# A change to a kernel

A Trainium2 kernel in raw Bass. Each change is traced through the code before it is run; then its result is given, and at the end why.

## The inputs

The reference program's inputs, by name, type and shape:

~~~text
x: float32 [100000, 128]
src: int32 [25000]
dst: int32 [25000]
edge_attr_50: float32 [25000, 50]
edge_weight: float32 [25000]
L0_gnn_W_n2m: float32 [128, 64]
L0_gnn_W_edge: float32 [50, 64]
L0_gnn_W_q: float32 [64, 64]
L0_gnn_b_q: float32 [64]
L0_gnn_W_k: float32 [64, 64]
L0_gnn_b_k: float32 [64]
L0_gnn_W_v: float32 [64, 64]
L0_gnn_b_v: float32 [64]
L0_gnn_W_e: float32 [64, 64]
L0_gnn_W_skip: float32 [64, 64]
L0_gnn_b_skip: float32 [64]
L0_gnn_W_beta: float32 [192, 1]
L0_gnn_W_m2n: float32 [64, 128]
L1_gnn_w1: float32 [128, 128]
L1_gnn_w2: float32 [128, 128]
L1_gnn_b: float32 [128]
~~~

## The kernel

This version passes the check below. Parts that the changes do not touch are left out, as marked.

~~~python
from contextlib import ExitStack
import concourse.bass as bass
from concourse import mybir
F32 = mybir.dt.float32
BF16 = mybir.dt.bfloat16
I32 = mybir.dt.int32
ALU = mybir.AluOpType
ACT = mybir.ActivationFunctionType
AX_X = mybir.AxisListType.X
P = 128
D = 128
DM = 64
R = 50
H = 4
C = DM // H
NJ = 4
GN = NJ * P
U = 4
EPS = 1e-5
TOP = 88.0
FAR = 1e38
NZ = 3
NP = 1
QSCALE = 1.0 / C ** 0.5
def wait(eng, sem, value):
    if not (isinstance(value, int) and value <= 0):
        eng.wait_ge(sem, value)
def live(k, lag, n):
    return not isinstance(k, int) or 0 <= k - lag < n
def back(k, u, it, lag):
    return k - lag, (u - lag) % U, it + (u - lag) // U
def uses(n, slot):
    return -(-(n - slot) // U)
def run_steps(eng, n, lag, step):
    first, whole = max(1, -(-lag // U)), (n - 1) // U
    for k in range(first * U):
        step(k, k % U, k // U)
    with eng.Fori(first, whole) as it:
        for u in range(U):
            step(it * U + u, u, it)
    for k in range(whole * U, n + lag):
        step(k, k % U, k // U)
def gnn_kernel(nc, x, xT, src, dst, ea, ew, w_n2mT, w_edgeT, w_q, b_q, w_k, b_k, w_v, b_v,
               w_e, w_skip, b_skip, w_beta, w_m2n, w_1, w_2, b_1, out):
    N = x.shape[0]
    E = src.shape[1]
    T = -(-E // (P * U)) * U
    EP = P * T
    G = -(-N // (GN * U)) * U
    assert G == T and G * GN - N < GN and EP - E < T
    VLAST = T - (EP - E)
    T2 = T // 2
    T4 = T // NJ
    h_tab = nc.dram_tensor("h_tab", (N, D), F32, kind="Internal").ap()
    hd_scr = nc.dram_tensor("hd_scr", (T2, P, 2 * D), F32, kind="Internal").ap()
    dst_tab = nc.dram_tensor("dst_s", (EP + 2, 1), I32, kind="Internal").ap()
    ea_s = nc.dram_tensor("ea_s", (EP, R), F32, kind="Internal").ap()
    ea_t = ea_s.rearrange("(p t) r -> p t r", p=P)
    src_tab = nc.dram_tensor("src_s", (E, 1), I32, kind="Internal").ap()
    ew_tab = nc.dram_tensor("ew_s", (E, 1), F32, kind="Internal").ap()
    dst_s, src_s, ew_s = (tab.rearrange("n a -> a n") for tab in (dst_tab, src_tab, ew_tab))
    with ExitStack() as ctx:
        def sb(name, shape, dt=F32):
            return ctx.enter_context(nc.sbuf_tensor(name, shape, dt))
        def sem(name):
            return ctx.enter_context(nc.semaphore(name))
        pt = ctx.enter_context(nc.psum_tensor("pt", [P, 2, 512], F32))
        pk = ctx.enter_context(nc.psum_tensor("pk", [P, 2, 512], F32))
        pd = ctx.enter_context(nc.psum_tensor("pd", [P, 2, NJ, 256], F32))
        pd_bank = pd[:, :, :, :].rearrange("p s (b j) n -> p s b (j n)", b=2)
        big = sb("big", [P, D * T])
        xdT_all = big[:, :].rearrange("p (t n) -> p t n", t=T)
        agg = xdT_all
        val = sb("val", [P, H, C, T])
        alpha = sb("alpha", [P, H, T])
        scan_buf = sb("scan_buf", [P, H * (4 * T + 1)])
        def scan_part(first, n):
            return scan_buf[:, H * first:H * (first + n)].rearrange("p (h t) -> p h t", h=H)
# ... lines 79 to 82 left out
        same = sb("same", [P, T])
# ... lines 84 to 91 left out
        ring_b = sb("ring_b", [P, U, D])
        pair = sb("pair", [P, 2, 2 * D])
# ... lines 94 to 100 left out
        o3 = sb("o3", [P, 2, 2 * DM])
        xg = sb("xg", [P, U, GN])
        xd2T = xg[:, :, 0:2 * D]
        hd2 = xg[:, :, 2 * D:4 * D]
        xgT = scan_buf[:, 0:U * GN].rearrange("p (u n) -> p u n", u=U)
        hpre = sb("hpre", [P, U, GN])
        hout_own = sb("hout", [P, 2, GN])
        hout = [hout_own[:, 0, :], hout_own[:, 1, :],
                scan_buf[:, U * GN:(U + 1) * GN], scan_buf[:, (U + 1) * GN:(U + 2) * GN]]
        idx2 = sb("idx2", [P, U, 2], I32)
        em = sb("em", [P, 2, NJ])
        ep = sb("ep", [P, 2, NJ])
        beta = sb("beta", [P, 2, NJ])
        stats = sb("stats", [P, U, NJ // 2, 2, 3])
        lv = sb("lv", [P, U, NJ // 2, 2])
        rs = sb("rs", [P, U, NJ // 2, 2])
        nb = sb("nb", [P, U, NJ // 2, 2])
        def rs_of(ju, i):
            return rs[:, ju, i // 2, i % 2:i % 2 + 1]
        def nb_of(ju, i):
            return nb[:, ju, i // 2, i % 2:i % 2 + 1]
        def mean_of(ju, i):
            return stats[:, ju, i // 2, i % 2, 1:2]
        ident = sb("ident", [P, P])
# ... lines 125 to 127 left out
        w_sx = sb("w_sx", [P, 2 * D + 1])
        r_o = sb("r_o", [P, 2, 2 * D + 1])
        r_c = sb("r_c", [DM, D + 1])
        ones3 = sb("ones3", [P, P], BF16)
        bias3 = sb("bias3", [P, 3 * D + 1], BF16)
        w1_sb = sb("w1_sb", [P, D])
        w2_sb = sb("w2_sb", [P, D])
        bias_x2 = bias3[:, 0:D + 1].rearrange("p (a n) -> p a n", a=1).to_broadcast([P, 2, D + 1])
        bias_z4 = bias3[:, 2 * D + 1:3 * D + 1].rearrange("p (a n) -> p a n", a=1).to_broadcast([P, NJ, D])
# ... lines 137 to 157 left out
        CH = EP // 8
# ... lines 159 to 174 left out
        S = {n: sem(n) for n in (
# ... lines 176 to 183 left out
            "agg_b2", "run_b2", "t_d2", "hT_d2", "mm_d2", "u_d2", "bn_d2", "lv_d2", "rs_d2", "out_d2", "na_d2",
            "ag_c", "t_c", "tc_c", "mm_c", "u_c", "bn_c", "lv_c", "rs_c", "z_c")}
        ring = {n: [sem(f"{n}{u}") for u in range(U)] for n in (
            "xs_in", "xd_in", "ea_in", "xg_in", "xgT_in", "h_st",
            "xl_in", "hd_st", "h_sc", "hs_in", "hg_in", "z_st", "hd_in", "z_sc")}
        last = T // U * 16
        n0 = N - GN
        def node0(g):
            return n0 if isinstance(g, int) and g == G - 1 else g * GN
        def rows_of(tab, g):
            b = node0(g)
            if isinstance(b, int):
                return tab[b:b + GN, :].rearrange("(p j) f -> p (j f)", j=NJ)
            return tab[bass.ds(b, GN), :].rearrange("(p j) f -> p (j f)", j=NJ)
        def store_group(eng, tab, st, j, ju):
            if isinstance(j, int) and j == G - 1:
                for q in range(U):
                    eng.wait_ge(ring[st][q], last - (16 if q == ju else 0))
            eng.dma_start(rows_of(tab, j), hout[ju]).then_inc(ring[st][ju], 16)
        block = ctx.enter_context(nc.Block())
        @block.sync
        def _(sp):
# ... lines 206 to 256 left out
            sp.wait_ge(S["mv_a"], T)
            sp.wait_ge(S["pre_d1"], G)
            def step_b1(k, u, it):
                if live(k, 0, T2):
                    wait(sp, S["mm_b1"], k - U + 1)
                    sp.dma_start(xd2T[:, u, :], (xdT_all[:, 2 * k:2 * k + 2, :] if isinstance(k, int)
                                 else xdT_all[:, bass.ds(k * 2, 2), :]).rearrange("p a n -> p (a n)"))\
                        .then_inc(ring["xl_in"][u], 16)
                if live(k, 5, T2):
                    j, ju, _ = back(k, u, it, 5)
                    wait(sp, S["h_b1"], j + 1)
                    wait(sp, S["na_b1"], j + 1)
                    sp.dma_start(hd_scr[j, :, :] if isinstance(j, int)
                                 else hd_scr[bass.ds(j, 1), :, :].rearrange("a p n -> (a p) n"),
                                 hd2[:, ju, :]).then_inc(ring["hd_st"][ju], 16)
            run_steps(sp, T2, 5, step_b1)
            def step_b2(k, u, it):
                if live(k, 0, G):
                    wait(sp, S["u_d2"], k - U + 1)
                    sp.dma_start(xg[:, u, :], rows_of(h_tab, k)).then_inc(ring["hg_in"][u], 16)
            for q in range(U):
                sp.wait_ge(ring["h_sc"][q], 32 * uses(T2, q))
                sp.wait_ge(ring["hd_st"][q], 16 * uses(T2, q))
            sp.wait_ge(S["mm_b1"], T2)
            run_steps(sp, G, 0, step_b2)
# ... lines 282 to 294 left out
        def _(gp):
# ... lines 296 to 352 left out
                    gp.tensor_copy(xdT_all[:, j, :], ring_c[:, j % 2, :]).then_inc(S["mv_a"], 1)
# ... lines 354 to 367 left out
            for q in range(U):
                gp.wait_ge(ring["h_st"][q], last)
            for k in range(T2):
                u = k % U
                gp.wait_ge(S["h_b1"], k + 1)
                gp.wait_ge(S["na_b1"], k + 1)
                for i in range(2):
                    gp.indirect_dma_start(out=h_tab[:, :],
                                          out_offset=bass.IndirectOffsetOnAxis(ap=sidx[:, 2 * k + i:2 * k + i + 1], axis=0),
                                          in_=hd2[:, u, i * D:(i + 1) * D], in_offset=None, bounds_check=top_row,
                                          oob_is_err=False).then_inc(ring["h_sc"][u], 16)
            for q in range(U):
                gp.wait_ge(ring["h_sc"][q], 32 * uses(T2, q))
# ... lines 381 to 407 left out
        def _(pe):
# ... lines 409 to 455 left out
            pe.transpose(pt[:, 1, 0:DM + H], cumT[0:DM + H, 0:P], ident[0:DM + H, 0:DM + H]).then_inc(S["sc_pe"], 1)
            pe.wait_ge(S["sc"], 6)
            def step_b1(k, u, it):
                if live(k, 0, T2):
                    wait(pe, S["os_b1"], k + 1)
                    wait(pe, S["oT_b1"], k - 1)
                    pe.transpose(pt[:, u % 2, 0:P], o3[:, u % 2, :], ident[:, :]).then_inc(S["t_b1"], 1)
                if live(k, 1, T2):
                    j, ju, itj = back(k, u, it, 1)
                    wait(pe, ring["xl_in"][ju], 16 * (itj + 1))
                    wait(pe, S["oT_b1"], j + 1)
                    wait(pe, S["pre_b1"], j - 1)
                    for i in range(2):
                        o = pd_bank[:, ju % 2, i, 0:2 * D + 1]
                        pe.matmul(o, ones3[:, :], bias3[:, 0:2 * D + 1], start=True, stop=False)
                        pe.matmul(o, xd2T[:, ju, i * D:(i + 1) * D], w_sx[:, :], start=False, stop=False)
                        mm = pe.matmul(o, ring_b[:, ju % 2, :], r_o[:, i, :], start=False, stop=True)
                    mm.then_inc(S["mm_b1"], 1)
            run_steps(pe, T2, 1, step_b1)
            pe.wait_ge(S["pre_b1"], T2)
            def step_b2(k, u, it):
                if live(k, 0, G):
                    wait(pe, ring["hg_in"][u], 16 * (it + 1))
                    wait(pe, S["hT_d2"], k - 1)
                    for j in range(NJ):
                        mm = pe.transpose(pt[:, u % 2, j * P:(j + 1) * P], xg[:, u, j * D:(j + 1) * D], ident[:, :])
                    mm.then_inc(S["t_d2"], 1)
                if live(k, 1, G):
                    g, gu, _ = back(k, u, it, 1)
                    wait(pe, S["hT_d2"], g + 1)
                    wait(pe, S["u_d2"], g - 1)
                    pe.matmul(pk[:, gu % 2, :].rearrange("p (j f) -> p j f", j=NJ), ones3[:, :], bias_z4,
                              start=True, stop=False)
                    for j in range(NJ):
                        mm = pe.matmul(pk[:, gu % 2, j * D:(j + 1) * D], xgT[:, gu % 2, j * P:(j + 1) * P],
                                       w1_sb[:, :], start=False, stop=j == NJ - 1)
                    mm.then_inc(S["mm_d2"], 1)
            run_steps(pe, G, 1, step_b2)
# ... lines 494 to 524 left out
        def inv_std(act, spread, per, log_v, r, mv_sem, lv_sem, rs_sem, j):
            wait(act, mv_sem, j + 1)
            act.activation(log_v, spread, ACT.Ln, bias=eps_c[:, 0:1], scale=per).then_inc(lv_sem, 1)
            wait(act, lv_sem, j + 1)
            act.activation(r, log_v, ACT.Exp, scale=-0.5).then_inc(rs_sem, 1)
        def exp_minus(act, e, logit, cl_sem, em_sem, j):
            act.activation(e, logit, ACT.Relu, bias=top_c[:, 0:1]).then_inc(cl_sem, 1)
            wait(act, cl_sem, j + 1)
            act.activation(e, e, ACT.Exp, bias=top_c[:, 0:1], scale=-1.0).then_inc(em_sem, 1)
# ... lines 534 to 536 left out
        def _(act):
# ... lines 538 to 550 left out
            def scale_rows(ju, n, first=0):
                for i in range(first, n):
                    ins = act.activation(hout[ju][:, i * D:(i + 1) * D], hpre[:, ju, i * D:(i + 1) * D],
                                         ACT.Identity, bias=nb_of(ju, i), scale=rs_of(ju, i))
                return ins
# ... lines 556 to 593 left out
            def step_b1(k, u, it):
                if live(k, 0, T2):
                    wait(act, S["t_b1"], k + 1)
                    wait(act, S["mm_b1"], k - 1)
                    act.activation(ring_b[:, u % 2, :], pt[:, u % 2, 0:P], ACT.Copy).then_inc(S["oT_b1"], 1)
                if live(k, 1, T2):
                    j, ju, _ = back(k, u, it, 1)
                    wait(act, S["mm_b1"], j + 1)
                    wait(act, S["pre_b1"], j - 1)
                    exp_minus(act, em[:, ju % 2, 0:2], pd_bank[:, ju % 2, :, D], S["cl_b1"], S["em_b1"], j)
                    act.activation(pair[:, ju % 2, :].rearrange("p (i f) -> p i f", i=2),
                                   pd_bank[:, ju % 2, :, D + 1:2 * D + 1], ACT.Copy).then_inc(S["xb_b1"], 1)
                if live(k, 4, T2):
                    j, ju, itj = back(k, u, it, 4)
                    wait(act, S["h_b1"], j + 1)
                    wait(act, ring["h_sc"][ju], 32 * itj)
                    wait(act, ring["hd_st"][ju], 16 * itj)
                    for i in range(NP):
                        ins = act.activation(hd2[:, ju, i * D:(i + 1) * D], hpre[:, ju, i * D:(i + 1) * D],
                                             ACT.Identity, bias=nb_of(ju, i), scale=rs_of(ju, i))
                    ins.then_inc(S["na_b1"], 1)
                if live(k, 2, T2):
                    j, ju, _ = back(k, u, it, 2)
                    inv_std(act, stats[:, ju, 0, :, 2], 1.0 / D, lv[:, ju, 0, :], rs[:, ju, 0, :],
                            S["bn_b1"], S["lv_b1"], S["rs_b1"], j)
            run_steps(act, T2, 4, step_b1)
            act.wait_ge(S["sc"], 6)
            def step_b2(k, u, it):
                if live(k, 0, G):
                    wait(act, S["t_d2"], k + 1)
                    wait(act, S["mm_d2"], k - 1)
                    act.activation(xgT[:, u % 2, :], pt[:, u % 2, :], ACT.Copy).then_inc(S["hT_d2"], 1)
                if live(k, 4, G):
                    j, ju, itj = back(k, u, it, 4)
                    wait(act, S["out_d2"], j + 1)
                    wait(act, ring["z_st"][ju], 16 * itj)
                    scale_rows(ju, NZ).then_inc(S["na_d2"], 1)
                if live(k, 5, G):
                    j, ju, _ = back(k, u, it, 5)
                    wait(act, S["na_d2"], j + 1)
                    store_group(act, out, "z_st", j, ju)
                if live(k, 2, G):
                    j, ju, _ = back(k, u, it, 2)
                    inv_std(act, stats[:, ju, :, :, 2], 1.0 / D, lv[:, ju, :, :], rs[:, ju, :, :],
                            S["bn_d2"], S["lv_d2"], S["rs_d2"], j)
            run_steps(act, T, 5, step_b2)
# ... lines 640 to 652 left out
        def _(dve):
            chain = [0]
            s_ch = sem("chain")
            def link(ins):
                chain[0] += 1
                ins.then_inc(s_ch, 1)
                dve.wait_ge(s_ch, chain[0])
# ... lines 660 to 677 left out
            dve.tensor_tensor(r_o[0:DM, 0, D:D + 1], beta_w[:, 0:1], beta_w[:, 2:3], ALU.add).then_inc(S["r_o"], 1)
# ... lines 679 to 740 left out
            def pair_stats(ju, pairs):
                for i in range(pairs):
                    two = hpre[:, ju, 2 * i * D:2 * (i + 1) * D].rearrange("p (j f) -> p f j", j=2)
                    ins = dve.bn_stats(stats[:, ju, i, :, :].rearrange("p j s -> p (j s)"), two)
                return ins
            def neg_mean(ju, pairs):
                return dve.scalar_tensor_tensor(out=nb[:, ju, 0:pairs, :], in0=stats[:, ju, 0:pairs, :, 1],
                                                scalar=-1.0, in1=rs[:, ju, 0:pairs, :], op0=ALU.mult, op1=ALU.mult)
            def normalise(to, pieces, ju, n, first=0):
                for i in range(first, n):
                    ins = dve.tensor_scalar(to(i), pieces(i), mean_of(ju, i), rs_of(ju, i),
                                            ALU.subtract, ALU.mult)
                return ins
# ... lines 754 to 797 left out
            dve.tensor_copy(sum_b[:, 0:H], pfar[:, T - 1:T].to_broadcast([P, H])).then_inc(S["sc"], 1)
# ... lines 799 to 836 left out
            dve.tensor_copy(sum_b[:, DM:DM + H], cdec[:, :, T - 1]).then_inc(S["sc"], 1)
# ... lines 838 to 861 left out
            def step_b1(k, u, it):
                if live(k, 0, T2):
                    wait(dve, S["t_b1"], k - 1)
                    dve.tensor_copy(o3[:, u % 2, :].rearrange("p (i h c) -> p h c i", i=2, h=H),
                                    val[:, :, :, 2 * k:2 * k + 2] if isinstance(k, int)
                                    else val[:, :, :, bass.ds(k * 2, 2)]).then_inc(S["os_b1"], 1)
                if live(k, 2, T2):
                    j, ju, _ = back(k, u, it, 2)
                    wait(dve, S["em_b1"], j + 1)
                    dve.tensor_scalar(ep[:, ju % 2, 0:2], em[:, ju % 2, 0:2], 1.0, None, ALU.add)\
                        .then_inc(S["ep_b1"], 1)
                    wait(dve, S["ep_b1"], j + 1)
                    dve.reciprocal(beta[:, ju % 2, 0:2], ep[:, ju % 2, 0:2]).then_inc(S["be_b1"], 1)
                    wait(dve, S["xb_b1"], j + 1)
                    wait(dve, S["h_b1"], j - U + 2)
                    wait(dve, S["na_b1"], j - U + 2)
                    wait(dve, S["be_b1"], j + 1)
                    for i in range(2):
                        ins = dve.scalar_tensor_tensor(out=hpre[:, ju, i * D:(i + 1) * D],
                                                       in0=pd_bank[:, ju % 2, i, 0:D], scalar=beta[:, ju % 2, i:i + 1],
                                                       in1=pair[:, ju % 2, i * D:(i + 1) * D],
                                                       op0=ALU.mult, op1=ALU.add)
                    ins.then_inc(S["pre_b1"], 1)
                    wait(dve, S["pre_b1"], j + 1)
                    pair_stats(ju, 1).then_inc(S["bn_b1"], 1)
                if live(k, 3, T2):
                    j, ju, itj = back(k, u, it, 3)
                    wait(dve, S["rs_b1"], j + 1)
                    neg_mean(ju, 1)
                    wait(dve, ring["h_sc"][ju], 32 * itj)
                    wait(dve, ring["hd_st"][ju], 16 * itj)
                    normalise(lambda i: hd2[:, ju, i * D:(i + 1) * D],
                              lambda i: hpre[:, ju, i * D:(i + 1) * D], ju, 2, NP).then_inc(S["h_b1"], 1)
            run_steps(dve, T2, 3, step_b1)
            dve.wait_ge(S["na_b1"], T2)
            dve.tensor_tensor_scan(psame[:, :], same[:, :], ones_t[:, :], 1.0, ALU.mult, ALU.mult)
            def step_b2(k, u, it):
                if live(k, 4, T) and (not isinstance(k, int) or k > 4):
                    j = k - 4
                    wait(dve, S["agg_b2"], j + 1)
                    wait(dve, S["run_b2"], j - 1)
                    if isinstance(j, int):
                        now, before, sk = agg[:, j, :], agg[:, j - 1, :], same[:, j:j + 1]
                    else:
                        now = agg[:, bass.ds(j, 1), :].rearrange("p a n -> p (a n)")
                        before = agg[:, bass.ds(j - 1, 1), :].rearrange("p a n -> p (a n)")
                        sk = same[:, bass.ds(j, 1)]
                    dve.scalar_tensor_tensor(out=now, in0=before, scalar=sk, in1=now, op0=ALU.mult, op1=ALU.add)\
                        .then_inc(S["run_b2"], 1)
                if live(k, 1, G):
                    j, ju, itj = back(k, u, it, 1)
                    wait(dve, S["out_d2"], j - U + 1)
                    wait(dve, S["na_d2"], j - U + 1)
                    wait(dve, S["mm_d2"], j + 1)
                    wait(dve, ring["hg_in"][ju], 16 * (itj + 1))
                    dve.scalar_tensor_tensor(out=hpre[:, ju, :], in0=pk[:, ju % 2, :], scalar=0.0,
                                             in1=xg[:, ju, :], op0=ALU.max, op1=ALU.add).then_inc(S["u_d2"], 1)
                if live(k, 3, G):
                    g, gu, itg = back(k, u, it, 3)
                    wait(dve, S["rs_d2"], g + 1)
                    neg_mean(gu, NJ // 2)
                    wait(dve, ring["z_st"][gu], 16 * itg)
                    normalise(lambda i: hout[gu][:, i * D:(i + 1) * D],
                              lambda i: hpre[:, gu, i * D:(i + 1) * D], gu, NJ, NZ).then_inc(S["out_d2"], 1)
                if live(k, 1, G):
                    wait(dve, S["u_d2"], j + 1)
                    pair_stats(ju, NJ // 2).then_inc(S["bn_d2"], 1)
            run_steps(dve, G, 5, step_b2)
# ... lines 930 to 932 left out
            dve.tensor_copy(sum_b, psame[:, T - 1:T].to_broadcast([P, D])).then_inc(S["sc"], 1)
# ... lines 934 to 966 left out
_OUT = ((100000, 128), "float32")
def kernel(**inputs):
# ... lines 969 to 975 left out
    whole = n // GN
# ... lines 977 to 989 left out
    args = {k: nc.dram_tensor(f"in_{k}", v.shape, _mybir.dt.from_np(v.dtype), kind="ExternalInput").ap()
            for k, v in arrays.items()}
    out = nc.dram_tensor("out_z", _OUT[0], _mybir.dt.from_np(_np.dtype(_OUT[1])), kind="ExternalOutput").ap()
# ... lines 993 to 996 left out
~~~

## The check

Each version is built for the chip and then run in the instruction-level simulator with its race detector on. The run must end, and the outputs must be finite and agree with the reference within bounds. A version can fail by a data race, a semaphore race, a deadlock, NaN or inf, wrong values, a read of memory that it has not written, or a refusal by the build. The simulator fills memory that was never written with NaN and refuses most reads of bytes that still belong to an earlier tile.

## Change 1, to the kernel above

~~~diff
--- before.py
+++ after.py
@@ -51,6 +51,7 @@
     VLAST = T - (EP - E)
     T2 = T // 2
     T4 = T // NJ
+    G1 = T2 // 2
     h_tab = nc.dram_tensor("h_tab", (N, D), F32, kind="Internal").ap()
     hd_scr = nc.dram_tensor("hd_scr", (T2, P, 2 * D), F32, kind="Internal").ap()
     dst_tab = nc.dram_tensor("dst_s", (EP + 2, 1), I32, kind="Internal").ap()
@@ -100,10 +101,15 @@
         prod = sb("prod", [P, 2, DM])
         o3 = sb("o3", [P, 2, 2 * DM])
         xg = sb("xg", [P, U, GN])
-        xd2T = xg[:, :, 0:2 * D]
-        hd2 = xg[:, :, 2 * D:4 * D]
+        alpha_row = alpha[:, :, :].rearrange("p h t -> p (h t)")
+        hd2 = [alpha_row[:, 2 * D * i:2 * D * (i + 1)] for i in range(3)]             + [ring_b[:, 2:4, :].rearrange("p a f -> p (a f)")]
+        stats_b = sb("stats_b", [P, U, 2, 3])
+        lv_b = sb("lv_b", [P, U, 2])
+        rs_b = sb("rs_b", [P, U, 2])
+        nb_b = sb("nb_b", [P, U, 2])
         xgT = scan_buf[:, 0:U * GN].rearrange("p (u n) -> p u n", u=U)
         hpre = sb("hpre", [P, U, GN])
+        hpre_b = scan_buf[:, 2 * GN:4 * GN].rearrange("p (u n) -> p u n", u=U)
         hout_own = sb("hout", [P, 2, GN])
         hout = [hout_own[:, 0, :], hout_own[:, 1, :],
                 scan_buf[:, U * GN:(U + 1) * GN], scan_buf[:, (U + 1) * GN:(U + 2) * GN]]
@@ -185,7 +191,7 @@
             "ag_c", "t_c", "tc_c", "mm_c", "u_c", "bn_c", "lv_c", "rs_c", "z_c")}
         ring = {n: [sem(f"{n}{u}") for u in range(U)] for n in (
             "xs_in", "xd_in", "ea_in", "xg_in", "xgT_in", "h_st",
-            "xl_in", "hd_st", "h_sc", "hs_in", "hg_in", "z_st", "hd_in", "z_sc")}
+            "hd_st", "h_sc", "hs_in", "hg_in", "z_st", "hd_in", "z_sc")}
         last = T // U * 16
         n0 = N - GN
         def node0(g):
@@ -200,6 +206,8 @@
                 for q in range(U):
                     eng.wait_ge(ring[st][q], last - (16 if q == ju else 0))
             eng.dma_start(rows_of(tab, j), hout[ju]).then_inc(ring[st][ju], 16)
+        def bank_of(g):
+            return (g - G1 + 1) % 2 if g >= G1 else 0
         block = ctx.enter_context(nc.Block())
         @block.sync
         def _(sp):
@@ -254,31 +262,28 @@
                     wait(sp, S["na_d1"], j + 1)
                     store_group(sp, h_tab, "h_st", j, ju)
             run_steps(sp, T, 5, step_a)
-            sp.wait_ge(S["mv_a"], T)
+            for q in range(U):
+                sp.wait_ge(ring["h_st"][q], last)
+            def load_h(g):
+                if g >= U:
+                    sp.wait_ge(S["u_d2"], g - U + 1)
+                sp.dma_start(xg[:, g % U, :], rows_of(h_tab, g)).then_inc(ring["hg_in"][g % U], 16)
+            sp.wait_ge(S["mm_d1"], G)
             sp.wait_ge(S["pre_d1"], G)
-            def step_b1(k, u, it):
-                if live(k, 0, T2):
-                    wait(sp, S["mm_b1"], k - U + 1)
-                    sp.dma_start(xd2T[:, u, :], (xdT_all[:, 2 * k:2 * k + 2, :] if isinstance(k, int)
-                                 else xdT_all[:, bass.ds(k * 2, 2), :]).rearrange("p a n -> p (a n)"))\
-                        .then_inc(ring["xl_in"][u], 16)
-                if live(k, 5, T2):
-                    j, ju, _ = back(k, u, it, 5)
-                    wait(sp, S["h_b1"], j + 1)
-                    wait(sp, S["na_b1"], j + 1)
-                    sp.dma_start(hd_scr[j, :, :] if isinstance(j, int)
-                                 else hd_scr[bass.ds(j, 1), :, :].rearrange("a p n -> (a p) n"),
-                                 hd2[:, ju, :]).then_inc(ring["hd_st"][ju], 16)
-            run_steps(sp, T2, 5, step_b1)
-            def step_b2(k, u, it):
-                if live(k, 0, G):
-                    wait(sp, S["u_d2"], k - U + 1)
-                    sp.dma_start(xg[:, u, :], rows_of(h_tab, k)).then_inc(ring["hg_in"][u], 16)
+            for g in range(U):
+                load_h(g)
+            for s in range(T2 + 5):
+                j, g = s - 5, s // 2 + 2
+                if j >= 0:
+                    sp.wait_ge(S["h_b1"], j + 1)
+                    sp.wait_ge(S["na_b1"], j + 1)
+                    sp.dma_start(hd_scr[j, :, :], hd2[j % U]).then_inc(ring["hd_st"][j % U], 16)
+                if s % 2 == 1 and U <= g < G1 + 2:
+                    load_h(g)
+            for g in range(G1 + 2, G):
+                load_h(g)
             for q in range(U):
-                sp.wait_ge(ring["h_sc"][q], 32 * uses(T2, q))
                 sp.wait_ge(ring["hd_st"][q], 16 * uses(T2, q))
-            sp.wait_ge(S["mm_b1"], T2)
-            run_steps(sp, G, 0, step_b2)
             for q in range(T4):
                 u = q % U
                 if q < U:
@@ -374,7 +379,7 @@
                 for i in range(2):
                     gp.indirect_dma_start(out=h_tab[:, :],
                                           out_offset=bass.IndirectOffsetOnAxis(ap=sidx[:, 2 * k + i:2 * k + i + 1], axis=0),
-                                          in_=hd2[:, u, i * D:(i + 1) * D], in_offset=None, bounds_check=top_row,
+                                          in_=hd2[u][:, i * D:(i + 1) * D], in_offset=None, bounds_check=top_row,
                                           oob_is_err=False).then_inc(ring["h_sc"][u], 16)
             for q in range(U):
                 gp.wait_ge(ring["h_sc"][q], 32 * uses(T2, q))
@@ -455,42 +460,55 @@
             pe.wait_ge(S["sc"], 5)
             pe.transpose(pt[:, 1, 0:DM + H], cumT[0:DM + H, 0:P], ident[0:DM + H, 0:DM + H]).then_inc(S["sc_pe"], 1)
             pe.wait_ge(S["sc"], 6)
-            def step_b1(k, u, it):
-                if live(k, 0, T2):
-                    wait(pe, S["os_b1"], k + 1)
-                    wait(pe, S["oT_b1"], k - 1)
-                    pe.transpose(pt[:, u % 2, 0:P], o3[:, u % 2, :], ident[:, :]).then_inc(S["t_b1"], 1)
-                if live(k, 1, T2):
-                    j, ju, itj = back(k, u, it, 1)
-                    wait(pe, ring["xl_in"][ju], 16 * (itj + 1))
-                    wait(pe, S["oT_b1"], j + 1)
-                    wait(pe, S["pre_b1"], j - 1)
-                    for i in range(2):
-                        o = pd_bank[:, ju % 2, i, 0:2 * D + 1]
-                        pe.matmul(o, ones3[:, :], bias3[:, 0:2 * D + 1], start=True, stop=False)
-                        pe.matmul(o, xd2T[:, ju, i * D:(i + 1) * D], w_sx[:, :], start=False, stop=False)
-                        mm = pe.matmul(o, ring_b[:, ju % 2, :], r_o[:, i, :], start=False, stop=True)
-                    mm.then_inc(S["mm_b1"], 1)
-            run_steps(pe, T2, 1, step_b1)
-            pe.wait_ge(S["pre_b1"], T2)
-            def step_b2(k, u, it):
-                if live(k, 0, G):
-                    wait(pe, ring["hg_in"][u], 16 * (it + 1))
-                    wait(pe, S["hT_d2"], k - 1)
-                    for j in range(NJ):
-                        mm = pe.transpose(pt[:, u % 2, j * P:(j + 1) * P], xg[:, u, j * D:(j + 1) * D], ident[:, :])
-                    mm.then_inc(S["t_d2"], 1)
-                if live(k, 1, G):
-                    g, gu, _ = back(k, u, it, 1)
-                    wait(pe, S["hT_d2"], g + 1)
-                    wait(pe, S["u_d2"], g - 1)
-                    pe.matmul(pk[:, gu % 2, :].rearrange("p (j f) -> p j f", j=NJ), ones3[:, :], bias_z4,
-                              start=True, stop=False)
-                    for j in range(NJ):
-                        mm = pe.matmul(pk[:, gu % 2, j * D:(j + 1) * D], xgT[:, gu % 2, j * P:(j + 1) * P],
-                                       w1_sb[:, :], start=False, stop=j == NJ - 1)
-                    mm.then_inc(S["mm_d2"], 1)
-            run_steps(pe, G, 1, step_b2)
+            def b1_turn(k):
+                pe.wait_ge(S["os_b1"], k + 1)
+                if k > 0:
+                    pe.wait_ge(S["oT_b1"], k)
+                pe.transpose(pt[:, 1, 0:P], o3[:, k % 2, :], ident[:, :]).then_inc(S["t_b1"], 1)
+            def b1_product(j):
+                pe.wait_ge(S["oT_b1"], j + 1)
+                if j > 1:
+                    pe.wait_ge(S["pre_b1"], j - 1)
+                for i in range(2):
+                    o = pd_bank[:, j % 2, i, 0:2 * D + 1]
+                    pe.matmul(o, ones3[:, :], bias3[:, 0:2 * D + 1], start=True, stop=False)
+                    pe.matmul(o, xdT_all[:, 2 * j + i, :], w_sx[:, :], start=False, stop=False)
+                    mm = pe.matmul(o, ring_b[:, j % 2, :], r_o[:, i, :], start=False, stop=True)
+                mm.then_inc(S["mm_b1"], 1)
+            def d2_turn(g):
+                pe.wait_ge(ring["hg_in"][g % U], 16 * (g // U + 1))
+                if g == G1:
+                    pe.wait_ge(S["oT_b1"], T2)
+                elif 0 < g <= G1 + 1:
+                    pe.wait_ge(S["hT_d2"], g if g < G1 else g - 1)
+                elif g > 0:
+                    pe.wait_ge(S["hT_d2"], g - 1)
+                for i in range(NJ):
+                    mm = pe.transpose(pt[:, bank_of(g), i * P:(i + 1) * P], xg[:, g % U, i * D:(i + 1) * D], ident[:, :])
+                mm.then_inc(S["t_d2"], 1)
+            def d2_product(g):
+                pe.wait_ge(S["hT_d2"], g + 1)
+                if g > 1:
+                    pe.wait_ge(S["u_d2"], g - 1)
+                pe.matmul(pk[:, g % 2, :].rearrange("p (j f) -> p j f", j=NJ), ones3[:, :], bias_z4,
+                          start=True, stop=False)
+                for i in range(NJ):
+                    mm = pe.matmul(pk[:, g % 2, i * D:(i + 1) * D], xgT[:, g % 2, i * P:(i + 1) * P],
+                                   w1_sb[:, :], start=False, stop=i == NJ - 1)
+                mm.then_inc(S["mm_d2"], 1)
+            for s in range(T2 + 1):
+                if s < T2:
+                    b1_turn(s)
+                if s > 0:
+                    b1_product(s - 1)
+                if s % 2 == 0 and s < T2:
+                    d2_turn(s // 2)
+                    if s > 0:
+                        d2_product(s // 2 - 1)
+            for g in range(G1, G + 1):
+                if g < G:
+                    d2_turn(g)
+                d2_product(g - 1)
             pe.wait_ge(S["u_d2"], G)
             pe.wait_ge(S["sc"], 7)
             pe.transpose(pt[:, 0, 0:P], sum_a, ident[:, :])
@@ -591,52 +609,73 @@
             act.wait_ge(S["sc"], 3)
             act.activation(decay[:, :, :], decay[:, :, :], ACT.Exp).then_inc(S["sc_act"], 1)
             act.activation(alpha[:, :, :], alpha[:, :, :], ACT.Exp).then_inc(S["sc_act"], 1)
-            def step_b1(k, u, it):
-                if live(k, 0, T2):
-                    wait(act, S["t_b1"], k + 1)
-                    wait(act, S["mm_b1"], k - 1)
-                    act.activation(ring_b[:, u % 2, :], pt[:, u % 2, 0:P], ACT.Copy).then_inc(S["oT_b1"], 1)
-                if live(k, 1, T2):
-                    j, ju, _ = back(k, u, it, 1)
-                    wait(act, S["mm_b1"], j + 1)
-                    wait(act, S["pre_b1"], j - 1)
-                    exp_minus(act, em[:, ju % 2, 0:2], pd_bank[:, ju % 2, :, D], S["cl_b1"], S["em_b1"], j)
-                    act.activation(pair[:, ju % 2, :].rearrange("p (i f) -> p i f", i=2),
-                                   pd_bank[:, ju % 2, :, D + 1:2 * D + 1], ACT.Copy).then_inc(S["xb_b1"], 1)
-                if live(k, 4, T2):
-                    j, ju, itj = back(k, u, it, 4)
-                    wait(act, S["h_b1"], j + 1)
-                    wait(act, ring["h_sc"][ju], 32 * itj)
-                    wait(act, ring["hd_st"][ju], 16 * itj)
-                    for i in range(NP):
-                        ins = act.activation(hd2[:, ju, i * D:(i + 1) * D], hpre[:, ju, i * D:(i + 1) * D],
-                                             ACT.Identity, bias=nb_of(ju, i), scale=rs_of(ju, i))
-                    ins.then_inc(S["na_b1"], 1)
-                if live(k, 2, T2):
-                    j, ju, _ = back(k, u, it, 2)
-                    inv_std(act, stats[:, ju, 0, :, 2], 1.0 / D, lv[:, ju, 0, :], rs[:, ju, 0, :],
+            def b1_evict(k):
+                act.wait_ge(S["t_b1"], k + 1)
+                if k > 1:
+                    act.wait_ge(S["mm_b1"], k - 1)
+                act.activation(ring_b[:, k % 2, :], pt[:, 1, 0:P], ACT.Copy).then_inc(S["oT_b1"], 1)
+            def b1_gate(j):
+                act.wait_ge(S["mm_b1"], j + 1)
+                if j > 1:
+                    act.wait_ge(S["pre_b1"], j - 1)
+                exp_minus(act, em[:, j % 2, 0:2], pd_bank[:, j % 2, :, D], S["cl_b1"], S["em_b1"], j)
+                act.activation(pair[:, j % 2, :].rearrange("p (i f) -> p i f", i=2),
+                               pd_bank[:, j % 2, :, D + 1:2 * D + 1], ACT.Copy).then_inc(S["xb_b1"], 1)
+            def b1_rows(j):
+                ju = j % U
+                act.wait_ge(S["h_b1"], j + 1)
+                if j >= U:
+                    act.wait_ge(ring["h_sc"][ju], 32 * (j // U))
+                    act.wait_ge(ring["hd_st"][ju], 16 * (j // U))
+                for i in range(NP):
+                    ins = act.activation(hd2[ju][:, i * D:(i + 1) * D], hpre_b[:, ju, i * D:(i + 1) * D],
+                                         ACT.Identity, bias=nb_b[:, ju, i:i + 1], scale=rs_b[:, ju, i:i + 1])
+                ins.then_inc(S["na_b1"], 1)
+            def d2_evict(g):
+                act.wait_ge(S["t_d2"], g + 1)
+                if g > 1:
+                    act.wait_ge(S["mm_d2"], g - 1)
+                act.activation(xgT[:, g % 2, :], pt[:, bank_of(g), :], ACT.Copy).then_inc(S["hT_d2"], 1)
+            def d2_rows(g):
+                act.wait_ge(S["out_d2"], g + 1)
+                if g >= U:
+                    act.wait_ge(ring["z_st"][g % U], 16 * (g // U))
+                scale_rows(g % U, NZ).then_inc(S["na_d2"], 1)
+            def d2_store(g):
+                act.wait_ge(S["na_d2"], g + 1)
+                store_group(act, out, "z_st", g, g % U)
+            def d2_spread(g):
+                inv_std(act, stats[:, g % U, :, :, 2], 1.0 / D, lv[:, g % U, :, :], rs[:, g % U, :, :],
+                        S["bn_d2"], S["lv_d2"], S["rs_d2"], g)
+            act.wait_ge(S["sc"], 6)
+            for s in range(T2 + 4):
+                if s < T2:
+                    b1_evict(s)
+                if 0 <= s - 1 < T2:
+                    b1_gate(s - 1)
+                if 0 <= s - 4:
+                    b1_rows(s - 4)
+                if 0 <= s - 2 < T2:
+                    j = s - 2
+                    inv_std(act, stats_b[:, j % U, :, 2], 1.0 / D, lv_b[:, j % U, :], rs_b[:, j % U, :],
                             S["bn_b1"], S["lv_b1"], S["rs_b1"], j)
-            run_steps(act, T2, 4, step_b1)
-            act.wait_ge(S["sc"], 6)
-            def step_b2(k, u, it):
-                if live(k, 0, G):
-                    wait(act, S["t_d2"], k + 1)
-                    wait(act, S["mm_d2"], k - 1)
-                    act.activation(xgT[:, u % 2, :], pt[:, u % 2, :], ACT.Copy).then_inc(S["hT_d2"], 1)
-                if live(k, 4, G):
-                    j, ju, itj = back(k, u, it, 4)
-                    wait(act, S["out_d2"], j + 1)
-                    wait(act, ring["z_st"][ju], 16 * itj)
-                    scale_rows(ju, NZ).then_inc(S["na_d2"], 1)
-                if live(k, 5, G):
-                    j, ju, _ = back(k, u, it, 5)
-                    wait(act, S["na_d2"], j + 1)
-                    store_group(act, out, "z_st", j, ju)
-                if live(k, 2, G):
-                    j, ju, _ = back(k, u, it, 2)
-                    inv_std(act, stats[:, ju, :, :, 2], 1.0 / D, lv[:, ju, :, :], rs[:, ju, :, :],
-                            S["bn_d2"], S["lv_d2"], S["rs_d2"], j)
-            run_steps(act, T, 5, step_b2)
+                g = s // 2
+                if s < T2 and s % 2 == 0:
+                    d2_evict(g)
+                    if g >= 4:
+                        d2_rows(g - 4)
+                    if g >= 5:
+                        d2_store(g - 5)
+                elif s < T2 and g >= 2:
+                    d2_spread(g - 2)
+            for g in range(G1, G + 5):
+                if g < G:
+                    d2_evict(g)
+                if g - 4 < G:
+                    d2_rows(g - 4)
+                d2_store(g - 5)
+                if g - 2 < G:
+                    d2_spread(g - 2)
             for k in range(T4 + 3):
                 if k < T4:
                     u = k % 2
@@ -859,74 +898,100 @@
                                         .to_broadcast([P, C, T]), ALU.mult)
             ins.then_inc(S["sc"], 1)
             dve.wait_ge(S["sc"], 6)
-            def step_b1(k, u, it):
-                if live(k, 0, T2):
-                    wait(dve, S["t_b1"], k - 1)
-                    dve.tensor_copy(o3[:, u % 2, :].rearrange("p (i h c) -> p h c i", i=2, h=H),
-                                    val[:, :, :, 2 * k:2 * k + 2] if isinstance(k, int)
-                                    else val[:, :, :, bass.ds(k * 2, 2)]).then_inc(S["os_b1"], 1)
-                if live(k, 2, T2):
-                    j, ju, _ = back(k, u, it, 2)
-                    wait(dve, S["em_b1"], j + 1)
-                    dve.tensor_scalar(ep[:, ju % 2, 0:2], em[:, ju % 2, 0:2], 1.0, None, ALU.add)\
-                        .then_inc(S["ep_b1"], 1)
-                    wait(dve, S["ep_b1"], j + 1)
-                    dve.reciprocal(beta[:, ju % 2, 0:2], ep[:, ju % 2, 0:2]).then_inc(S["be_b1"], 1)
-                    wait(dve, S["xb_b1"], j + 1)
-                    wait(dve, S["h_b1"], j - U + 2)
-                    wait(dve, S["na_b1"], j - U + 2)
-                    wait(dve, S["be_b1"], j + 1)
-                    for i in range(2):
-                        ins = dve.scalar_tensor_tensor(out=hpre[:, ju, i * D:(i + 1) * D],
-                                                       in0=pd_bank[:, ju % 2, i, 0:D], scalar=beta[:, ju % 2, i:i + 1],
-                                                       in1=pair[:, ju % 2, i * D:(i + 1) * D],
-                                                       op0=ALU.mult, op1=ALU.add)
-                    ins.then_inc(S["pre_b1"], 1)
-                    wait(dve, S["pre_b1"], j + 1)
-                    pair_stats(ju, 1).then_inc(S["bn_b1"], 1)
-                if live(k, 3, T2):
-                    j, ju, itj = back(k, u, it, 3)
-                    wait(dve, S["rs_b1"], j + 1)
-                    neg_mean(ju, 1)
-                    wait(dve, ring["h_sc"][ju], 32 * itj)
-                    wait(dve, ring["hd_st"][ju], 16 * itj)
-                    normalise(lambda i: hd2[:, ju, i * D:(i + 1) * D],
-                              lambda i: hpre[:, ju, i * D:(i + 1) * D], ju, 2, NP).then_inc(S["h_b1"], 1)
-            run_steps(dve, T2, 3, step_b1)
-            dve.wait_ge(S["na_b1"], T2)
             dve.tensor_tensor_scan(psame[:, :], same[:, :], ones_t[:, :], 1.0, ALU.mult, ALU.mult)
-            def step_b2(k, u, it):
-                if live(k, 4, T) and (not isinstance(k, int) or k > 4):
-                    j = k - 4
-                    wait(dve, S["agg_b2"], j + 1)
-                    wait(dve, S["run_b2"], j - 1)
-                    if isinstance(j, int):
-                        now, before, sk = agg[:, j, :], agg[:, j - 1, :], same[:, j:j + 1]
-                    else:
-                        now = agg[:, bass.ds(j, 1), :].rearrange("p a n -> p (a n)")
-                        before = agg[:, bass.ds(j - 1, 1), :].rearrange("p a n -> p (a n)")
-                        sk = same[:, bass.ds(j, 1)]
-                    dve.scalar_tensor_tensor(out=now, in0=before, scalar=sk, in1=now, op0=ALU.mult, op1=ALU.add)\
-                        .then_inc(S["run_b2"], 1)
-                if live(k, 1, G):
-                    j, ju, itj = back(k, u, it, 1)
-                    wait(dve, S["out_d2"], j - U + 1)
-                    wait(dve, S["na_d2"], j - U + 1)
-                    wait(dve, S["mm_d2"], j + 1)
-                    wait(dve, ring["hg_in"][ju], 16 * (itj + 1))
-                    dve.scalar_tensor_tensor(out=hpre[:, ju, :], in0=pk[:, ju % 2, :], scalar=0.0,
-                                             in1=xg[:, ju, :], op0=ALU.max, op1=ALU.add).then_inc(S["u_d2"], 1)
-                if live(k, 3, G):
-                    g, gu, itg = back(k, u, it, 3)
-                    wait(dve, S["rs_d2"], g + 1)
-                    neg_mean(gu, NJ // 2)
-                    wait(dve, ring["z_st"][gu], 16 * itg)
-                    normalise(lambda i: hout[gu][:, i * D:(i + 1) * D],
-                              lambda i: hpre[:, gu, i * D:(i + 1) * D], gu, NJ, NZ).then_inc(S["out_d2"], 1)
-                if live(k, 1, G):
-                    wait(dve, S["u_d2"], j + 1)
-                    pair_stats(ju, NJ // 2).then_inc(S["bn_d2"], 1)
-            run_steps(dve, G, 5, step_b2)
+            def b1_gather_o(k):
+                if k > 1:
+                    dve.wait_ge(S["t_b1"], k - 1)
+                dve.tensor_copy(o3[:, k % 2, :].rearrange("p (i h c) -> p h c i", i=2, h=H),
+                                val[:, :, :, 2 * k:2 * k + 2]).then_inc(S["os_b1"], 1)
+            def b1_mix(j):
+                ju = j % U
+                dve.wait_ge(S["em_b1"], j + 1)
+                dve.tensor_scalar(ep[:, j % 2, 0:2], em[:, j % 2, 0:2], 1.0, None, ALU.add).then_inc(S["ep_b1"], 1)
+                dve.wait_ge(S["ep_b1"], j + 1)
+                dve.reciprocal(beta[:, j % 2, 0:2], ep[:, j % 2, 0:2]).then_inc(S["be_b1"], 1)
+                dve.wait_ge(S["xb_b1"], j + 1)
+                if j >= U:
+                    dve.wait_ge(S["h_b1"], j - U + 1)
+                    dve.wait_ge(S["na_b1"], j - U + 1)
+                dve.wait_ge(S["be_b1"], j + 1)
+                for i in range(2):
+                    ins = dve.scalar_tensor_tensor(out=hpre_b[:, ju, i * D:(i + 1) * D], in0=pd_bank[:, j % 2, i, 0:D],
+                                                   scalar=beta[:, j % 2, i:i + 1],
+                                                   in1=pair[:, j % 2, i * D:(i + 1) * D], op0=ALU.mult, op1=ALU.add)
+                ins.then_inc(S["pre_b1"], 1)
+                dve.wait_ge(S["pre_b1"], j + 1)
+                dve.bn_stats(stats_b[:, ju, :, :].rearrange("p j s -> p (j s)"),
+                             hpre_b[:, ju, :].rearrange("p (j f) -> p f j", j=2)).then_inc(S["bn_b1"], 1)
+            def b1_rows(j):
+                ju = j % U
+                dve.wait_ge(S["rs_b1"], j + 1)
+                dve.scalar_tensor_tensor(out=nb_b[:, ju, :], in0=stats_b[:, ju, :, 1], scalar=-1.0, in1=rs_b[:, ju, :],
+                                         op0=ALU.mult, op1=ALU.mult)
+                if j >= U:
+                    dve.wait_ge(ring["h_sc"][ju], 32 * (j // U))
+                    dve.wait_ge(ring["hd_st"][ju], 16 * (j // U))
+                for i in range(NP, 2):
+                    ins = dve.tensor_scalar(hd2[ju][:, i * D:(i + 1) * D], hpre_b[:, ju, i * D:(i + 1) * D],
+                                            stats_b[:, ju, i, 1:2], rs_b[:, ju, i:i + 1], ALU.subtract, ALU.mult)
+                ins.then_inc(S["h_b1"], 1)
+            def run_sum(t):
+                dve.wait_ge(S["agg_b2"], t + 1)
+                if t > 1:
+                    dve.wait_ge(S["run_b2"], t - 1)
+                if t > 0:
+                    dve.scalar_tensor_tensor(out=agg[:, t, :], in0=agg[:, t - 1, :], scalar=same[:, t:t + 1],
+                                             in1=agg[:, t, :], op0=ALU.mult, op1=ALU.add).then_inc(S["run_b2"], 1)
+            def d2_relu(j):
+                ju = j % U
+                if j >= U:
+                    dve.wait_ge(S["out_d2"], j - U + 1)
+                    dve.wait_ge(S["na_d2"], j - U + 1)
+                dve.wait_ge(S["mm_d2"], j + 1)
+                dve.wait_ge(ring["hg_in"][ju], 16 * (j // U + 1))
+                dve.scalar_tensor_tensor(out=hpre[:, ju, :], in0=pk[:, j % 2, :], scalar=0.0, in1=xg[:, ju, :],
+                                         op0=ALU.max, op1=ALU.add).then_inc(S["u_d2"], 1)
+            def d2_rows(g):
+                gu = g % U
+                dve.wait_ge(S["rs_d2"], g + 1)
+                neg_mean(gu, NJ // 2)
+                if g >= U:
+                    dve.wait_ge(ring["z_st"][gu], 16 * (g // U))
+                normalise(lambda i: hout[gu][:, i * D:(i + 1) * D],
+                          lambda i: hpre[:, gu, i * D:(i + 1) * D], gu, NJ, NZ).then_inc(S["out_d2"], 1)
+            def d2_stats(j):
+                dve.wait_ge(S["u_d2"], j + 1)
+                pair_stats(j % U, NJ // 2).then_inc(S["bn_d2"], 1)
+            for s in range(T2 + 3):
+                if s < T2:
+                    b1_gather_o(s)
+                if 0 <= s - 2 < T2:
+                    b1_mix(s - 2)
+                if 0 <= s - 3:
+                    b1_rows(s - 3)
+                g = s // 2
+                if s < T2 and s % 2 == 0 and g >= 2:
+                    d2_stats(g - 2)
+                elif s < T2 and s % 2 == 1:
+                    if g >= 1:
+                        d2_relu(g - 1)
+                    if g >= 3:
+                        d2_rows(g - 3)
+            d2_stats(G1 - 2)
+            done = 0
+            for g in range(G1, G + 3):
+                ready = min(T, max(0, T * (g - G1) // (G - G1) - 6))
+                for t in range(done, ready):
+                    run_sum(t)
+                done = max(done, ready)
+                if g - 1 < G:
+                    d2_relu(g - 1)
+                if g - 3 < G:
+                    d2_rows(g - 3)
+                if g - 1 < G:
+                    d2_stats(g - 1)
+            for t in range(done, T):
+                run_sum(t)
             dve.wait_ge(S["na_d2"], G)
             dve.wait_ge(S["run_b2"], T - 1)
             dve.tensor_copy(sum_a, agg[:, T - 1, :])
~~~

### Trace

1. The diff in order, without judgement.
- `G1 = T2 // 2` is new.
- `hd2` moves from `xg` to three slices of `alpha` plus `ring_b[:, 2:4, :]`. `stats_b`, `lv_b`, `rs_b` and `nb_b` are new. `hpre_b` is a view of `scan_buf` 1024..2047.
- `xl_in` is dropped. `bank_of` picks a bank of `pt`.
- SP: `load_h` reads `h_tab` into `xg` during b1; the waits on `mv_a`, `h_sc` and `mm_b1` go, and waits on `h_st` and `mm_d1` come.
- GpSimd: only the source name of the scatter changes.
- PE, ACT and DVE: b1 and the first G1 groups of d2 are interleaved, fully unrolled. `psame` is computed earlier, and `run_sum` runs in the d2 tail.

2. Sizes. N = 100000 and GN = 512 give G = 196, so T = 196, T2 = 98, G1 = 49. `alpha` has 4·196 = 784 floats, and three slices of 256 end at 768, which fits. `ring_b` slots 2 and 3 hold 256 floats. `scan_buf` has 4·785 = 3140 floats: in d2 `xgT` uses only slots 0 and 1 (`g % 2`), 0..1023; `hpre_b` is 1024..2047; `hout[2]` and `hout[3]` are 2048..3071. Nothing overlaps. Space grows by 96+32+32+32 = 192 bytes a partition, so no space sum is formed.

3. Is `scan_buf` or `alpha` still in use when b1 starts? ACT and PE now wait `S["sc"]` >= 6, and DVE waits it too, after the multiply that increments it. Later readers of `alpha`, and the home of `psame`, lie in left-out lines. The old b2 also overwrote `scan_buf` 0..3071 before `psame` was read, so `psame` is not there. No visible fault.

4. PSUM. `b1_turn(k)` writes `pt` bank 1 after `oT_b1` >= k. `d2_turn(g)` for g < 49 writes bank 0 after `hT_d2` >= g. At g = 49, bank (0+1)%2 = 1, after `oT_b1` >= 98. At g = 50, bank 0, last used by g = 48, and the wait is `hT_d2` >= 49. At g = 51, bank 1, last used by 49, wait 50. For `pk`, `d2_product(g)` waits `u_d2` >= g-1, which is relu g-2. `pd_bank` is rewritten after `pre_b1` >= j-1. DVE reads it only after `xb_b1`, so ACT is out. Each bank starts a group with `start=True`. Closed.

5. Coverage. PE turns 0..48 and makes products 0..47 in the loop; its tail does turn 49, product 48, up to product 195. DVE reaches relu 47 at s = 97 and stats 46 at s = 96, and the explicit `d2_stats(G1 - 2)` gives 47. The tail starts relu 48, rows 46, stats 48. ACT ends with evict 48, rows 44, store 43, spread 46, and the tail starts at 49, 45, 44, 47, ending with store 195. SP loads 0..3, then 4 at s = 5 to 50 at s = 97, then 51..195. Each occurs once.

6. Does it deadlock? PE step s needs `os_b1` s+1, the head of DVE step s. DVE step s-1 needs `rs_b1` from ACT step s-2 and `mm_d2` from PE step s-2 or earlier. ACT `inv_std` at step s needs DVE's mix(s-2), whose `em_b1` comes from ACT step s-1. SP load 4 at s = 5 needs relu 0, at DVE step 3; PE wants it at step 8. DVE's `hd_st` wait for j needs SP's store j-4, at SP step j+1. No cycle is visible; GpSimd's agg lines are left out.

7. Slots. `b1_mix(j)` waits `h_b1` and `na_b1` >= j-3 before reusing `hpre_b`, `stats_b`, `nb_b`. `hd2[j % U]` waits `h_sc` and `hd_st` at 32 and 16 times j//U. `xg` reuse waits `u_d2` >= g-3, after the relu that depends on the matmul. `hout` is rewritten only after `hg_in`, which follows SP's `h_st` waits. Closed.

8. The removed `mv_a` wait: PE now reads `xdT_all[:, 2 * j + i, :]` directly. Who orders the GpSimd copies before it? The writers of `ring_c` are left out. The last columns, at j = 97, follow DVE's earlier `h_sc` waits, on scatters that GpSimd issues after its copies, but whether the copies are then complete rests on left-out lines. The early columns rest on left-out lines too, so no finding there. The later overwrite as `agg` follows GpSimd's own `h_b1` waits through k = 97, hence `mm_b1` 98.

9. The removed `h_sc` wait. GpSimd does `indirect_dma_start(out=h_tab[:, :], ...` for k = 0..97, and SP reads `rows_of(h_tab, g)`. Formerly SP waited `ring["h_sc"][q], 32 * uses(T2, q)` before any such load. Does something else order them? Load 0 is waited on by PE's `d2_turn(0)` at s = 0, before `b1_product(0)`, hence before scatter 0. Load 1 is awaited by PE only at s = 2, after `b1_product(0)` and `b1_product(1)`. Scatter 0 needs `h_b1` and `na_b1` >= 1; `b1_rows(0)` in DVE comes before any relu. So load 1 is not ordered with scatter 0.

10. The middle and end. SP's load 50 at s = 97 waits `u_d2` >= 47 and `h_b1` >= 93. That says data for scatter 92 was computed, not that scatter 92 landed. DVE's `h_sc` waits lag four steps, so the last four scatters have no consumer on SP's path. Loads from 51 on follow the SP loop, with `h_b1` = 98, while GpSimd issues scatter 97 on the same condition. Waits on `h_sc` in GpSimd order only GpSimd. The Trainium skill's DMA page says nothing orders DMAs across engines, and that the completion semaphore is the only ordering. The new `h_st` wait covers the plain stores, not the scatters.

11. Do rows really meet? Edges are laid as p·T + t, so a column spans partitions and its indices can lie anywhere in 100000 rows. A load covers 512 rows, and dozens of loads are open against several scatters of up to 256 rows. Overlap is very likely, whichever rows `sidx` drops through `bounds_check`. Values may survive, since `z_sc` appears to rewrite scattered nodes in `out`, but those lines are left out and this does not order the accesses.

12. Weighing. Banks, slots, trips and waits close. The `h_tab` loads against the scatters have no ordering at all; the first unordered pair is load 1 against scatter 0. Second is the possible hidden `mv_a` gap. The forecast is a DRAM data race, with doubt only over how indirect rows are followed by the detector.

Verdict before the run: it fails with a data race (chance of passing: 30 in 100).

### Result

The version failed with a data race.

~~~text
RaceCondition: Single-core race (core 0)
WRITE(h_tab) without proper synchronization with prior op READ(h_tab) that updates hg_in2 to 16, but this WRITE only waited on hg_in2 >= 0. Both are SDMA packets (numbered per (queue, engine) ring, over the whole run, in the order their producers registered them): prior is packets on HWDGE queue of SP (qSPDynamicHW) engines 0,1,2,3,4,5,6,7,8,9,10,11,12,13,14,15 (#819 on engine 0); current is packet #392 on SWDGE queue 0 (qPoolDynamic) engine 0: different DMA queues, and nothing but a waited semaphore orders packets across queues. Remedy: wait the earlier DMA's semaphore before issuing the late [cut]
Prior Instruction I-326 :  SP DMACopy out=[dt.float32@xg_set+1024:[[2048, 128], [1, 512]]] in=[dt.float32@h_tab_set+131072:[[512, 128], [1, 512]]] queue=qSPDynamicHW mode=Copy oob_is_err=True cce_op=AluOpType.bypass single_packet=False ant_dge_precooked=True  update:S[hg_in2]+=16
Current Instruction I-3056 :  PL DMACopy wait:S[na_b1]>=1 out=[dt.float32@h_tab_set:[[128, 100000], [1, 128]]] in=[dt.float32@alpha_set:[[784, 128], [1, 128]], dt.int32@sidx_set:[[196, 128], [1, 1]], R[Pool_val_99999_1286]] queue=qPoolDynamic mode=Copy oob_is_err=False cce_op=AluOpType.bypass single_packet=False ant_dge_precooked=False  update:S[h_sc0]+=16
~~~

## Trying a fix

Step 9 found it. The WRITE is I-3056, GpSimd's first scatter (`h_sc0`, `na_b1` >= 1); the READ is I-326, SP's load of group 2 (offset 131072, `hg_in2`). The remedy is cut. Early loads need an unscattered copy, finished before any scatter; waiting on `h_sc` would remove the overlap.

~~~diff
--- before.py
+++ after.py
@@ -54,4 +54,5 @@
     G1 = T2 // 2
     h_tab = nc.dram_tensor("h_tab", (N, D), F32, kind="Internal").ap()
+    h_own = nc.dram_tensor("h_own", (N, D), F32, kind="Internal").ap()
     hd_scr = nc.dram_tensor("hd_scr", (T2, P, 2 * D), F32, kind="Internal").ap()
     dst_tab = nc.dram_tensor("dst_s", (EP + 2, 1), I32, kind="Internal").ap()
@@ -192,5 +193,5 @@
         ring = {n: [sem(f"{n}{u}") for u in range(U)] for n in (
             "xs_in", "xd_in", "ea_in", "xg_in", "xgT_in", "h_st",
-            "hd_st", "h_sc", "hs_in", "hg_in", "z_st", "hd_in", "z_sc")}
+            "ho_st", "hd_st", "h_sc", "hs_in", "hg_in", "z_st", "hd_in", "z_sc")}
         last = T // U * 16
         n0 = N - GN
@@ -265,8 +266,17 @@
             for q in range(U):
                 sp.wait_ge(ring["h_st"][q], last)
+            for g in range(G):
+                if g >= U:
+                    sp.wait_ge(ring["ho_st"][g % U], 16 * (g // U))
+                if g == G - 1:
+                    for q in range(U):
+                        sp.wait_ge(ring["ho_st"][q], last - (16 if q == g % U else 0))
+                sp.dma_start(rows_of(h_own, g), rows_of(h_tab, g)).then_inc(ring["ho_st"][g % U], 16)
+            for q in range(U):
+                sp.wait_ge(ring["ho_st"][q], last)
             def load_h(g):
                 if g >= U:
                     sp.wait_ge(S["u_d2"], g - U + 1)
-                sp.dma_start(xg[:, g % U, :], rows_of(h_tab, g)).then_inc(ring["hg_in"][g % U], 16)
+                sp.dma_start(xg[:, g % U, :], rows_of(h_own, g)).then_inc(ring["hg_in"][g % U], 16)
             sp.wait_ge(S["mm_d1"], G)
             sp.wait_ge(S["pre_d1"], G)
@@ -373,4 +383,5 @@
             for q in range(U):
                 gp.wait_ge(ring["h_st"][q], last)
+                gp.wait_ge(ring["ho_st"][q], last)
             for k in range(T2):
                 u = k % U
~~~

The loads read `h_own`, which no scatter writes, and every copy out of `h_tab` lands before scatter 0. The last copy overlaps group 194, so it waits for all the others. Each of four semaphores ends at 49 · 16 = 784, and they replace the four of `xl_in`. Scattered nodes now get `out` rows from old values, so correctness likely rests on the later `z_sc` rewrite. A hidden `mv_a` gap or a fault in left-out lines remains possible, but passing is more likely. Chance of passing: 77 in 100.

The patched version passed the check.

The run confirms, in the simulator and not on a chip, that the patch cures the race: every load that raises `hg_in` reads `h_own`, and all copies land before any scatter. It adds a second table and 196 copies that neither these loads nor the scatters overlap. It also makes all groups read old rows, including 51 to 195, whose loads change 1 placed after scatters 0 to 93. That `out` stays right was a guess at the left-out `z_sc` lines; the outputs agreed within bounds.

## Why change 1 failed

The rule, from the Trainium skill's DMA page, is that the queues themselves do not order a DMA behind another on a different queue: wait on the earlier one's completion semaphore before issuing the later one. Before the change, SP waited `ring["h_sc"][q], 32 * uses(T2, q)` ahead of every `xg` load from `h_tab`, so no load could be open beside a scatter. Change 1 drops that wait, and GpSimd's waits on `h_b1` and `na_b1` >= 1 before scatter 0 do not imply that load 2 has completed.

The order is equally open on a chip. Harm to the output is unclear, since scattered rows are probably rewritten through the left-out `z_sc` code.

The trace in hindsight. The forecast was right. Step 9 decided it, through the lost `h_sc` wait.

Its pair is false: "load 1 is not ordered with scatter 0", repeated in step 12. ACT runs `d2_evict(1)` at s = 2, before `b1_rows(0)` at s = 4. It waits `t_d2` >= 2, hence PE's `hg_in` wait for load 1. The first open load is 2. Step 12's "no ordering at all" is false too: loads 0 and 1 come before every scatter, and DVE's `h_sc` waits with SP's `h_b1` >= 98 put scatters 0 to 93 before load 51 and all later loads. Only some of the pairs are open. Step 10's "order only GpSimd" cannot be told from the printed lines: in the tail DVE waits `agg_b2` before later relus, and SP waits on those relus, so scatters 94 to 97 also precede the last loads if GpSimd's left-out code raises `agg_b2` after its `h_sc` waits.

Step 3 is false in "overwrote `scan_buf` 0..3071": the old `xgT` used slots 0 and 1, so old b2 wrote 0..1023 and 2048..3071. That leaves 1024..2047, now `hpre_b`, uncovered by its argument about `psame`.

Steps 3 and 8 rest on left-out lines, and step 11 on a guess about indices. The patched version keeps the aliases and the dropped `mv_a` wait, so those doubts cleared in the simulator only.

To carry over. When loads from a DRAM table are moved ahead of a phase that scatters into it, follow each load's completion semaphore to the first scatter, and each scatter's to every later load. Include waits inherited through other engines' program order.
